# A change to a kernel

A Trainium2 kernel in raw Bass. Each change is traced through the code before it is run; then its result is given, and at the end why.

## The inputs

From the reference program:

~~~python
kernel_name = 'mk_xattn_seq_d1_seqx_r2_8eb94e'
_drawn_inputs = setup_inputs
def setup_inputs(seed: int=0):
    np.random.seed(seed)
    _w = jnp.asarray
    def _rec_inputs():
        import jax
        import jax.numpy as jnp
        _rk = jax.random.key(seed)
        x = -0.000125 + 0.9999 * jax.random.normal(jax.random.fold_in(_rk, 1), (16, 256, 1024), jnp.float32)
        _lenS = 256 - jax.random.randint(jax.random.fold_in(_rk, 7), (16,), 0, max(1, 256 // 4) + 1, jnp.int32)
        _lenS2 = 256 - jax.random.randint(jax.random.fold_in(_rk, 8), (16,), 0, max(1, 256 // 4) + 1, jnp.int32)
        _ctx_1024P = jax.random.normal(jax.random.fold_in(_rk, 11), (16, 16, 512), jnp.float32)
        _ctx_1024c = jax.random.dirichlet(jax.random.fold_in(_rk, 511), 0.3 * jnp.ones((16,), jnp.float32), (16, 256))
        _ctx_1024t = jnp.einsum('bsk,bkd->bsd', _ctx_1024c, _ctx_1024P)
        _ctx_1024t = _ctx_1024t * jax.lax.rsqrt(jnp.mean(jnp.square(_ctx_1024t)) + 1e-12) * 0.953939
        ctx_1024 = 4.13588e-05 + 0.999923 * (_ctx_1024t + 0.3 * jax.random.normal(jax.random.fold_in(_rk, 611), (16, 256, 512), jnp.float32))
        return (x, ctx_1024)
    x, ctx_1024 = _rec_inputs()
    def _L0_xattn_setup():
        import jax, jax.numpy as jnp
        import numpy as np
        EPS = 1e-06
        def _rmsnorm(x, w):
            var = jnp.mean(jnp.square(x), axis=-1, keepdims=True)
            return x * jax.lax.rsqrt(var + EPS) * w
        key = jax.random.key(seed)
        ks = jax.random.split(key, 6)
        B, N, M = (4, 2048, 1024)
        d_model, memory_dim = (1024, 512)
        hidden_states = jax.random.normal(ks[0], (B, N, d_model), dtype=jnp.float32)
        memory = jax.random.normal(ks[1], (B, M, memory_dim), dtype=jnp.float32)
        W_mem = jax.random.normal(ks[2], (d_model, memory_dim), dtype=jnp.float32) / np.sqrt(memory_dim)
        W_gate = jax.random.normal(ks[3], (d_model, 2 * d_model), dtype=jnp.float32) / np.sqrt(2 * d_model)
        b_gate = jax.random.normal(ks[4], (d_model,), dtype=jnp.float32) * 0.01
        norm_w = jnp.ones((d_model,), dtype=jnp.float32)
        return {'hidden_states': hidden_states, 'memory': memory, 'W_mem': W_mem, 'W_gate': W_gate, 'b_gate': b_gate, 'norm_w': norm_w}
    _L0_xattn_all = _L0_xattn_setup()
    _L0_xattn_in = {k: v for k, v in _L0_xattn_all.items() if k in ('W_mem', 'W_gate', 'b_gate', 'norm_w')}
    del _L0_xattn_all
    return {'x': x, 'ctx_1024': ctx_1024, 'L0_xattn_W_mem': _L0_xattn_in['W_mem'], 'L0_xattn_W_gate': _L0_xattn_in['W_gate'], 'L0_xattn_b_gate': _L0_xattn_in['b_gate'], 'L0_xattn_norm_w': _L0_xattn_in['norm_w']}
def setup_inputs(seed=0):
    import zlib
    import numpy as np
    out = dict(_drawn_inputs(seed))
    spreads = {'L0_xattn_norm_w': (1.0, 0.2)}
    factors = {'L0_xattn_b_gate': 50.264}
    for name, (base, spread) in spreads.items():
        noise = np.random.default_rng([zlib.crc32(name.encode()), seed]).standard_normal(out[name].shape)
        drawn = base * np.exp(spread * noise) if base else spread * noise
        out[name] = jnp.asarray(drawn.astype(out[name].dtype))
    for name, factor in factors.items():
        out[name] = (out[name] * factor).astype(out[name].dtype)
    return out
~~~

## The kernel

This version passes the check below. Parts that the changes do not touch are left out, as marked.

~~~python
from contextlib import ExitStack
import concourse.bass as bass
from concourse import mybir
F32 = mybir.dt.float32
F32R = mybir.dt.float32r
ACT = mybir.ActivationFunctionType
ALU = mybir.AluOpType
AX = mybir.AxisListType
PART = 128
BLK = 32
QUADS = PART // BLK
BANK = 512
EPS = 1e-6
def build(nc, x, ctx_in, w_mem, w_gate, b_gate, norm_w, out):
    B, N, D = x.shape
    M, E = ctx_in.shape[1:]
    NB, MB = N // PART, M // PART
    KD, KE = D // PART, E // PART
    HALVES = D // BANK
    DQ, EQ = D // QUADS, E // QUADS
    SCALE = 1.0 / float(D) ** 0.5
    DMA = 16
    with ExitStack() as ctx:
        def sem(name):
            return ctx.enter_context(nc.semaphore(name))
        def const(name, shape, dtype):
            return ctx.enter_context(nc.sbuf_tensor(name, shape, dtype))
        wt_h, wt_l = (const(f"wt_{s}", [PART, KE, D], F32R) for s in "hl")
        k_h, k_l = (const(f"k_{s}", [PART, KE, D], F32R) for s in "hl")
        g1_h = const("g1_h", [PART, KD, D], F32R)
# ... lines 31 to 37 stand in the diff
        def at(name, shape, dtype, mem, kb):
            return nc.alloc_sbuf_tensor_at(name, shape, dtype, offset=nc.lookup_mloc(mem).addr + kb * KB)
        norm = at("norm", [PART, D], F32, norm_mem, 0)
        g1_l = at("g1_l", [PART, KD, D], F32R, g1_l_mem, 0)
        wn_h = at("wn_h", [PART, KD, E], F32R, g1_l_mem, 0)
        wn_l = at("wn_l", [PART, KD, E], F32R, g1_l_mem, 16)
# ... lines 44 to 48 left out
        g2_l = at("g2_l", [PART, 2, 4, DQ], F32R, work, 24)
        ct_h = at("ct_h", [PART, KE, M], F32R, work, 32)
        ct_l = at("ct_l", [PART, KE, M], F32R, work, 36)
        pt_h = at("pt_h", [PART, KD, M], F32R, work, 32)
        pt_l = at("pt_l", [PART, KD, M], F32R, work, 40)
        pt32 = at("pt32", [PART, KD, M], F32, work, 40)
# ... lines 55 to 60 stand in the diff
        gate = at("gate", [PART, D], F32, work, 56)
        stage = at("stage", [PART, D], F32, work, 60)
        turned = at("turned", [PART, D], F32, work, 64)
        ring = [stage] + [at(f"ring{i}", [PART, D], F32, work, 48 + 4 * (i - 1)) for i in range(1, 4)]
        turned_bufs = [turned, at("turned_b", [PART, D], F32, norm_mem, 0),
# ... lines 66 to 68 left out
        meansq, guarded, rstd = stat[:, 8:8 + NB], stat[:, 10:10 + NB], stat[:, 12:12 + NB]
        minus_half, eps = stat[:, 14:15], stat[:, 15:16]
        half_sq = stat[:, 16:16 + HALVES]
        psum = ctx.enter_context(nc.psum_tensor("psum", [PART, 8, BANK], F32))
        def bank(i):
# ... lines 74 to 89 stand in the diff
        cn_high, cn_ready = sem("cn_high"), sem("cn_ready")
        p_mm, p_high, p_ready = sem("p_mm"), sem("p_high"), sem("p_ready")
        p_turned = sem("p_turned")
        pt_high, pt_ready = sem("pt_high"), sem("pt_ready")
# ... lines 94 to 108 stand in the diff
        pos = {item: n for n, item in enumerate(items)}
# ... lines 110 to 122 stand in the diff
            return mat[rows0:rows0 + n_rows, col0:col0 + n_cols].rearrange("(i c) f -> c i f", c=BLK)
        def on_stage(stage_buf, q, i_count):
            return stage_buf[BLK * q:BLK * q + BLK, :].rearrange("c (i f) -> c i f", i=i_count)
        def load_item(sp, n):
            kind, i = items[n]
            buf, done = ring[n % 4], ring_in[n % 4]
            for q in range(QUADS):
                if kind == "wn":
                    r0 = DQ * q + BLK * 2 * i
                    sp.dma_start(buf[BLK * q:BLK * q + BLK, :].rearrange("r (k e) -> r k e", k=2),
                                 w_mem[r0:r0 + 2 * BLK, :].rearrange("(k r) e -> r k e", k=2)).then_inc(done, DMA)
                elif kind in ("g1", "g2"):
                    g, h = g_piece(kind, i)
                    col = (D if kind == "g2" else 0) + DQ * q + PART * h
                    sp.dma_start(on_stage(buf, q, 8), blocks(w_gate, 256 * g, 256, col, PART)).then_inc(done, DMA)
                elif kind == "wt":
                    sp.dma_start(on_stage(buf, q, 8), blocks(w_mem, 256 * i, 256, EQ * q, EQ)).then_inc(done, DMA)
                elif kind == "ct":
                    sp.dma_start(on_stage(buf, q, 8), blocks(ctx_in[0], 0, M, EQ * q, EQ)).then_inc(done, DMA)
                else:
                    sp.dma_start(on_stage(buf, q, 4),
                                 blocks(x[0], PART * i, PART, DQ * q, DQ)).then_inc(done, DMA)
        def g_piece(kind, i):
            return (i // 2, i % 2) if kind == "g2" else (i % 4, i // 4)
        def turn_views(src, dst, i_count):
# ... lines 148 to 153 stand in the diff
            if kind == "wn":
                return (ring[n % 4][:, :].rearrange("p (k e) -> p k e", k=2),
                        wn_h[:, 2 * i:2 * i + 2, :], wn_l[:, 2 * i:2 * i + 2, :])
            if kind == "xt":
                v = src[:, :].rearrange("p (k n) -> p k n", k=KD)
# ... lines 159 to 167 left out
                return v, ct_h[:, :, :], ct_l[:, :, :]
            g, h = g_piece(kind, i)
            return (v, g1_h[:, 4 * h:4 * h + 4, 256 * g:256 * g + 256],
                    g1_l[:, 4 * h:4 * h + 4, 256 * g:256 * g + 256])
        def p_tile(t):
# ... lines 173 to 178 stand in the diff
        BLOCKS_BEFORE = NB * B - 1
        block = ctx.enter_context(nc.Block())
        @block.sync
# ... lines 182 to 241 stand in the diff
                             ).then_inc(out_done[NB - 1], DMA)
            for nb in range(NB):
# ... lines 244 to 255 stand in the diff
                    pool.wait_ge(item_h, n + 1)
                    if item[0] == "g1":
# ... lines 258 to 263 stand in the diff
                    pool.tensor_tensor(guarded[:, nb:nb + 1], meansq[:, nb:nb + 1], eps,
                                       ALU.add).then_inc(guarded_done, 1)
                    pool.wait_ge(guarded_done, done)
                    pool.tensor_tensor(rstd[:, nb:nb + 1], guarded[:, nb:nb + 1], minus_half,
                                       ALU.pow).then_inc(rstd_ready, 1)
# ... lines 269 to 273 left out
            pool.tensor_tensor(half_sq[:, 0:1], half_sq[:, 0:1], eps, ALU.add).then_inc(guarded_done, 1)
            pool.wait_ge(guarded_done, BLOCKS_BEFORE + 1)
            pool.wait_ge(sq_done, BLOCKS_BEFORE + 2)
            pool.tensor_tensor(guarded[:, 1:2], half_sq[:, 0:1], half_sq[:, 1:2], ALU.add).then_inc(guarded_done, 1)
            pool.wait_ge(guarded_done, BLOCKS_BEFORE + 2)
            pool.tensor_tensor(rstd[:, 1:2], guarded[:, 1:2], minus_half, ALU.pow).then_inc(rstd_ready, 1)
        @block.scalar
        def _(act):
            def copy(dst, src):
                return nc.scalar.activation(dst, src, ACT.Copy)
            def item(n):
                kind, i = items[n]
# ... lines 286 to 296 stand in the diff
                     psum[:, 4 * (g % 2):4 * (g % 2) + 4, 0:DQ]).then_inc(k_high, 1)
            for n in range(n_before_k):
                item(n)
                if items[n] in K_PARTS:
                    k_part(K_PARTS[items[n]])
            for i in range(4):
                item(pos["g1", i])
            k_part(3)
            def square(b, nb):
                act.wait_ge(f_ready, 2 * b + nb + 1)
                nc.scalar.activation(turned[:, :], xrow[nb][:, :], ACT.Square, scale=SCALE,
# ... lines 308 to 324 stand in the diff
                                         scale=SCALE, accum_out=rowsum[:, nb:nb + 1]).then_inc(exp_done, 1)
                act.wait_ge(s_mm, b + 1)
# ... lines 327 to 334 stand in the diff
                         bank(6 + i)).then_inc(tt_high, 1)
                if not last:
                    act.wait_ge(xt_used, b + 1)
                    for nb in range(NB):
                        act.wait_ge(xs_moved, 2 * b + nb + 1)
                        copy(xt_h[:, :, PART * nb:PART * nb + PART],
                             turned[:, :].rearrange("p (k n) -> p k n", k=KD)).then_inc(xt_high, 1)
                    act.wait_ge(cs_moved, b + 1)
                    act.wait_ge(m_mm, b + 1)
                    copy(ct_h[:, :, :], turned[:, :].rearrange("p (k n) -> p k n", k=KE)).then_inc(ct_high, 1)
                for nb in range(NB - 1 if last else NB):
                    done = 2 * b + nb + 1
                    act.wait_ge(z_ready, done)
                    nc.scalar.activation(gate[:, :], gate[:, :], ACT.Tanh, scale=0.5).then_inc(tanh_done, 1)
                    if nb == 0:
                        square(b, 0)
# ... lines 351 to 358 left out
            def square_half(half):
                act.wait_ge(f_ready, BLOCKS_BEFORE + half + 1)
# ... lines 361 to 368 left out
        def _(dve):
            def low(dst, src, high):
                return nc.vector.tensor_tensor(dst, src, high.bitcast(F32), ALU.subtract)
            def turn(n):
                kind, i = items[n]
                dve.wait_ge(ring_in[n % 4], ring_count(n))
                before = [m for m in range(n) if items[m][0] != "wn" and turned_buf(m) == turned_buf(n)]
# ... lines 376 to 389 stand in the diff
                low(k_l[:, :, cols], psum[:, 4 * (g % 2):4 * (g % 2) + 4, 0:DQ], k_h[:, :, cols]).then_inc(k_ready, 1)
            turn(0)
            for n in range(n_before_k):
                if n + 1 < n_before_k and items[n + 1][0] != "wn":
                    turn(n + 1)
                if items[n] not in POOL_ITEMS:
                    cut(n)
                if items[n] in K_PARTS:
                    k_part(K_PARTS[items[n]])
            for i in range(4):
                turn(pos["g1", i])
# ... lines 401 to 408 stand in the diff
                                               ALU.mult, ALU.mult).then_inc(row_ready, 1)
            def turn_p(b, mb):
                tile = psum[:, 4 * mb:4 * mb + 2, :].rearrange("p j (k q c) -> p (j k) q c", q=QUADS, c=BLK)
                for qm in range(QUADS):
                    col = PART * mb + BLK * qm
                    for q in range(QUADS):
# ... lines 415 to 444 stand in the diff
                nc.vector.tensor_scalar(negmax, rowmax, -SCALE, None, ALU.mult).then_inc(negmax_done, 1)
                dve.wait_ge(exp_done, 2 * b + 2)
                nc.vector.reciprocal(rowinv, rowsum).then_inc(inv_done, 1)
                dve.wait_ge(inv_done, b + 1)
# ... lines 449 to 469 stand in the diff
                for i in range(2):
                    dve.wait_ge(tt_high, 2 * b + i + 1)
                    rows = slice(2 * i, 2 * i + 2)
                    low(ctt_l[:, rows, :].rearrange("p j n -> p (j n)"), bank(6 + i),
                        ctt_h[:, rows, :].rearrange("p j n -> p (j n)")).then_inc(tt_ready, 1)
                if not last:
                    for nb in range(NB):
                        if nb == 1:
                            dve.wait_ge(xt_ready, 2 * b + 1)
                            turn_x(1)
                        dve.wait_ge(xt_high, 2 * b + nb + 1)
                        cols = slice(PART * nb, PART * nb + PART)
                        low(xt_l[:, :, cols], turned[:, :].rearrange("p (k n) -> p k n", k=KD),
# ... lines 483 to 489 stand in the diff
                        ct_h[:, :, :]).then_inc(ct_ready, 1)
                if first:
                    dve.wait_ge(consts_in, 2 * DMA)
                for nb in range(NB - 1 if last else NB):
                    done = 2 * b + nb + 1
                    dve.wait_ge(gate_mm, done)
                    if nb == 1:
                        dve.wait_ge(f_ready, done - 1)
                    nc.vector.tensor_tensor(gate[:, :], psum[:, 2 * nb:2 * nb + 2, :].rearrange("p h c -> p (h c)"),
                                            bias[:, :], ALU.add).then_inc(z_ready, 1)
                    if nb == 1:
                        scale_rows(b, 0)
                    dve.wait_ge(tanh_done, done)
# ... lines 503 to 512 stand in the diff
            batch(B - 1, False, True)
            nb = NB - 1
            def add_bias(half):
                dve.wait_ge(gate_mm, BLOCKS_BEFORE + half + 1)
                nc.vector.tensor_tensor(stage[:, HALF[half]], bank(2 * nb + half), bias[:, HALF[half]],
                                        ALU.add).then_inc(z_ready, 1)
            def gated_sum(half):
                count = BLOCKS_BEFORE + half + 1
                dve.wait_ge(tanh_done, count)
                nc.vector.scalar_tensor_tensor(stage[:, HALF[half]], stage[:, HALF[half]], 1.0,
                                               bank(4 + 2 * nb + half), ALU.add, ALU.mult).then_inc(gm_ready, 1)
                dve.wait_ge(gm_ready, count)
                dve.wait_ge(xrow_in[nb], DMA * B)
                nc.vector.scalar_tensor_tensor(xrow[nb][:, HALF[half]], stage[:, HALF[half]], 0.5,
                                               xrow[nb][:, HALF[half]], ALU.mult, ALU.add).then_inc(f_ready, 1)
            dve.wait_ge(cn_ready, B)
# ... lines 529 to 533 left out
            dve.wait_ge(rstd_ready, NB * B)
            for half in range(HALVES):
                nc.vector.scalar_tensor_tensor(xrow[nb][:, HALF[half]], xrow[nb][:, HALF[half]], rstd[:, nb:nb + 1],
                                               norm[:, HALF[half]], ALU.mult, ALU.mult).then_inc(row_ready, 1)
        @block.tensor
        def _(pe):
            def product(tiles, pairs, start=True, stop=True):
                last = [None] * len(tiles)
                for i, ((ah, al), moving) in enumerate(pairs):
# ... lines 543 to 545 left out
                    for t, (tile, (mh, ml)) in enumerate(zip(tiles, moving)):
                        last[t] = nc.tensor.matmul(tile, al, mh, start=False, stop=stop and i == len(pairs) - 1)
                return last
            for g in range(4):
                if g >= 2:
# ... lines 551 to 559 stand in the diff
                            cols = slice(PART * e, PART * e + PART)
                            last = product([psum[:, 4 * (g % 2) + e, 0:DQ]],
                                           [((wn_h[:, kd, cols], wn_l[:, kd, cols]),
                                             [(g2_h[:, h, n, :], g2_l[:, h, n, :])])],
                                           start=kd == 0, stop=kd == KD - 1)
                    last[0].then_inc(g2_used, 1)
            def batch(b, first, last_batch):
                if first:
                    pe.wait_ge(*is_cut(pos["ct", 0]))
                else:
                    pe.wait_ge(ct_ready, b)
                for mb in range(MB):
                    if first:
                        pe.wait_ge(k_ready, 3 + mb)
                    elif mb == 0:
                        pe.wait_ge(z_ready, 2 * b - 1)
                    else:
                        pe.wait_ge(gm_ready, 2 * b - 1)
                    rows = slice(PART * mb, PART * mb + PART)
                    tiles = [bank(p_tile(2 * mb + j)[2]) for j in range(2)]
                    for last in product(tiles, [((ct_h[:, k, rows], ct_l[:, k, rows]),
                                                 [(wt_h[:, k, cols], wt_l[:, k, cols]) for cols in HALF])
                                                for k in range(KE)]):
                        last.then_inc(p_mm, 1)
                def gate_x(nb, k0, k1):
                    rows = slice(PART * nb, PART * nb + PART)
                    return product([bank(2 * nb), bank(2 * nb + 1)],
                                   [((xt_h[:, k, rows], xt_l[:, k, rows]),
                                     [(g1_h[:, k, cols], g1_l[:, k, cols]) for cols in HALF])
                                    for k in range(k0, k1)], start=k0 == 0, stop=False)[-1]
                if first:
                    for i in range(4):
                        pe.wait_ge(*is_cut(pos["g1", i]))
                    pe.wait_ge(*is_cut(pos["xt", 1]))
                else:
                    pe.wait_ge(xt_ready, 2 * b)
                    pe.wait_ge(z_ready, 2 * b)
                gate_x(1, 0, 4)
                if first:
                    for i in range(4, 8):
# ... lines 600 to 629 stand in the diff
                    last = product([bank(6 + j // 2)[:, N * (j % 2):N * (j % 2) + N]],
                                   [((ctt_h[:, j, PART * mb:PART * mb + PART], ctt_l[:, j, PART * mb:PART * mb + PART]),
                                     [(at_h[:, mb, :], at_l[:, mb, :])]) for mb in range(MB)])
                    if j % 2:
                        last[0].then_inc(tt_mm, 1)
                def memory(nb):
# ... lines 636 to 638 left out
                    return product([bank(4 + 2 * nb), bank(5 + 2 * nb)],
                                   [((at_h[:, mb, rows], at_l[:, mb, rows]),
                                     [(p_natural(p_h, mb, half), p_natural(p_l, mb, half)) for half in range(HALVES)])
                                    for mb in range(MB)])[-1]
                def gate_m(nb, halves):
                    rows = slice(PART * nb, PART * nb + PART)
                    return product([bank(2 * nb + half) for half in halves],
# ... lines 646 to 651 stand in the diff
                    gate_m(0, (0, 1)).then_inc(gate_mm, 1)
                    gate_m(1, (0, 1)).then_inc(gate_mm, 1)
                else:
                    pe.wait_ge(tt_ready, 2 * b + 2)
# ... lines 656 to 678 left out
~~~

## The check

Each version is built for the chip and then run in the instruction-level simulator with its race detector on. The run must end, and the outputs must be finite and agree with the reference within bounds. A version can fail by a data race, a semaphore race, a deadlock, NaN or inf, wrong values, a read of memory that it has not written, or a refusal by the build. The simulator fills memory that was never written with NaN and refuses most reads of bytes that still belong to an earlier tile. The race detector takes semaphore waits and drains, with what follows from them, as order. Queue order serves between TensorE's matmuls and transposes, except in the row-tile case below; on another engine it does not order a compute instruction's write after an earlier compute instruction's read, whatever the distance. It also counts as data races, when nothing orders them, two engines on one PSUM bank and 32-partition quadrant, reads included; two matmuls from different row tiles of one tiling mode into one bank and quadrant; and two Pool instructions in which different Q7 cores both read or both write the same 16 partitions, the cores being counted from each operand's start partition. A wait on an engine's compute instruction covers its earlier compute instructions. Most reads of SBUF or PSUM bytes last written under another tensor's name are refused, padding included.

## Change 1, to the kernel above

~~~diff
--- before.py
+++ after.py
@@ -31,7 +31,6 @@
         g1_l_mem = const("g1_l_mem", [PART, KD * D], F32)
         bias = const("bias", [PART, D], F32)
         norm_mem = const("norm_mem", [PART, D], F32)
-        ident = const("ident", [PART, PART], F32)
         stat = const("stat", [PART, 32], F32)
         KB = 1024
         work = const("work", [PART, 68 * KB // 4], F32)
@@ -55,6 +54,7 @@
         prob = at("prob", [PART, NB, M], F32, work, 32)
         at_h = at("at_h", [PART, MB, N], F32R, work, 34)
         at_l = at("at_l", [PART, MB, N], F32R, work, 36)
+        at32 = at("at32", [PART, MB, N], F32, work, 36)
         ctt_h = at("ctt_h", [PART, KE, MB * PART], F32R, work, 40)
         ctt_l = at("ctt_l", [PART, KE, MB * PART], F32R, work, 44)
         xrow = [at(f"xrow{i}", [PART, D], F32, work, 48 + 4 * i) for i in range(NB)]
@@ -74,16 +74,18 @@
             return psum[:, i, :]
         ring_in = [sem(f"ring{i}_in") for i in range(4)]
         consts_in = sem("consts_in")
-        xs_in, cs_in, cn_in = sem("xs_in"), sem("cs_in"), sem("cn_in")
+        xs_in = [sem(f"xs{i}_in") for i in range(NB)]
+        cs_in, cn_in = sem("cs_in"), sem("cn_in")
         xrow_in = [sem(f"xrow{i}_in") for i in range(NB)]
         out_done = [sem(f"out{i}_done") for i in range(NB)]
-        ident_done = sem("ident_done")
+        consts_done = sem("consts_done")
         item_turned = sem("item_turned")
         item_h = sem("item_h")
         item_low = sem("item_low")
         item_low_pool = sem("item_low_pool")
         k_high, k_ready = sem("k_high"), sem("k_ready")
         g2_used = sem("g2_used")
+        half_turned, half_h, half_low = sem("half_turned"), sem("half_h"), sem("half_low")
         xs_moved, cs_moved = sem("xs_moved"), sem("cs_moved")
         xt_high, xt_ready, xt_used = sem("xt_high"), sem("xt_ready"), sem("xt_used")
         ct_high, ct_ready = sem("ct_high"), sem("ct_ready")
@@ -94,15 +96,15 @@
         s_mm = sem("s_mm")
         max_done, negmax_done = sem("max_done"), sem("negmax_done")
         exp_done, inv_done, prob_ready = sem("exp_done"), sem("inv_done"), sem("prob_ready")
-        at_mm, at_high, at_ready = sem("at_mm"), sem("at_high"), sem("at_ready")
+        at_turned, at_high, at_ready = sem("at_turned"), sem("at_high"), sem("at_ready")
         tt_mm, tt_high, tt_ready = sem("tt_mm"), sem("tt_high"), sem("tt_ready")
         m_mm, gate_mm = sem("m_mm"), sem("gate_mm")
         z_ready, tanh_done, gm_ready, f_ready = sem("z_ready"), sem("tanh_done"), sem("gm_ready"), sem("f_ready")
         sq_done, guarded_done, rstd_ready, row_ready = (sem("sq_done"), sem("guarded_done"), sem("rstd_ready"),
                                                        sem("row_ready"))
-        items = [("g2", 0), ("wn", 0), ("wn", 1), ("wn", 2), ("g2", 1), ("wn", 3)]
+        items = [("g2", 0), ("wn", 0), ("wn", 1), ("g2", 1), ("wn", 2), ("wn", 3)]
         for i in range(4):
-            items += [("wt", i), ("g2", i + 2)]
+            items += [("g2", i + 2), ("wt", i)]
         items += [("ct", 0), ("g2", 6), ("xt", 0), ("g2", 7), ("xt", 1)]
         n_before_k = len(items)
         items += [("g1", i) for i in range(8)]
@@ -110,13 +112,13 @@
         K_PARTS = {("g2", 2 * g + 3): g for g in range(3)}
         def turned_count(n):
             return sum(kind != "wn" for kind, _ in items[:n + 1])
-        POOL_ITEMS = {("wn", i) for i in range(1, 4)} | {("wt", i) for i in range(4)} | {("g1", i) for i in (1, 3, 5, 7)}
+        POOL_ITEMS = {("wn", i) for i in (2, 3)} | {("wt", i) for i in range(4)} | {("g1", i) for i in (1, 3, 4, 5)}
         def is_cut(n):
             by_pool = items[n] in POOL_ITEMS
             count = sum((item in POOL_ITEMS) == by_pool for item in items[:n + 1])
             return (item_low_pool if by_pool else item_low), count
         def turned_buf(n):
-            return (n - pos["g1", 4]) % 2 if n >= pos["g1", 4] else (turned_count(n) - turned_count(pos["g1", 0])) % 4
+            return turned_count(n) % 4
         def ring_count(n):
             return DMA * QUADS * (n // 4 + 1)
         def blocks(mat, rows0, n_rows, col0, n_cols):
@@ -148,6 +150,11 @@
             k = D // (i_count * BLK)
             return (src[:, :].rearrange("p (i k r) -> p k i r", i=i_count, k=k),
                     dst[:, :].rearrange("p (k i c) -> p k i c", k=k, i=i_count))
+        def halves(n, *views):
+            if n > 1:
+                return [(False, views)]
+            k = views[0].shape[1] // 2
+            return [(True, [v[:, :k] for v in views]), (False, [v[:, k:] for v in views])]
         def item_parts(n):
             kind, i = items[n]
             src = turned_bufs[turned_buf(n)]
@@ -173,6 +180,9 @@
             return t // 2, t % 2, (0, 1, 4, 5)[t]
         def p_cols(buf, mb, j):
             return buf[:, mb, BANK * j:BANK * j + BANK]
+        PT_PARTS = [(0, slice(0, KD)), (1, slice(0, KD // 2)), (1, slice(KD // 2, KD))]
+        def pt_part(buf, mb, chunks):
+            return buf[:, chunks, PART * mb:PART * mb + PART]
         def p_natural(buf, mb, half):
             return buf[:, mb, :].rearrange("p (k q r) -> p q k r", k=KD, q=QUADS)[:, 2 * half:2 * half + 2]
         HALF = [slice(BANK * half, BANK * half + BANK) for half in range(HALVES)]
@@ -182,60 +192,69 @@
         def _(sp):
             for n in range(4):
                 load_item(sp, n)
-            sp.dma_start(bias[:, :], b_gate.rearrange("(a d) -> a d", a=1).to_broadcast((PART, D))
-                         ).then_inc(consts_in, DMA)
             for n in range(4, len(items)):
                 if items[n - 4][0] == "wn":
                     sp.wait_ge(*is_cut(n - 4))
                 else:
                     sp.wait_ge(item_turned, turned_count(n - 4))
                 load_item(sp, n)
+            sp.dma_start(bias[:, :], b_gate.rearrange("(a d) -> a d", a=1).to_broadcast((PART, D))
+                         ).then_inc(consts_in, DMA)
             def load_c_rows(b, first):
                 if first:
                     sp.wait_ge(item_turned, turned_count(24))
                 else:
-                    sp.wait_ge(cs_moved, b)
+                    sp.wait_ge(xs_moved, 2 * b)
                 sp.dma_start(stage[:, :].rearrange("p (m e) -> p m e", m=MB),
                              ctx_in[bass.ds(b, 1)].rearrange("a (m p) e -> p (a m) e", p=PART)).then_inc(cn_in, DMA)
-            def load_x_rows(b, first):
+            def rows_of(array, b, nb):
+                return array[bass.ds(b, 1), PART * nb:PART * nb + PART, :].rearrange("a p d -> p (a d)")
+            def load_x_rows(b, nb):
+                sp.dma_start(xrow[nb][:, :], rows_of(x, b, nb)).then_inc(xrow_in[nb], DMA)
+            def store_rows(b, nb):
+                sp.wait_ge(row_ready, 2 * b + nb + 1)
+                sp.dma_start(rows_of(out, b, nb), xrow[nb][:, :]).then_inc(out_done[nb], DMA)
+            def batch(b, first):
                 for nb in range(NB):
-                    if first:
+                    if nb == 1:
+                        sp.wait_ge(cn_ready, b)
+                    elif first:
                         sp.wait_ge(item_turned, turned_count(len(items) - 1))
                     else:
-                        sp.wait_ge(out_done[nb], DMA * b)
-                    sp.dma_start(xrow[nb][:, :],
-                                 x[bass.ds(b, 1), PART * nb:PART * nb + PART, :].rearrange("a p d -> p (a d)")
-                                 ).then_inc(xrow_in[nb], DMA)
-            def store_rows(b, n_blocks=NB):
-                for nb in range(n_blocks):
-                    sp.wait_ge(row_ready, 2 * b + nb + 1)
-                    sp.dma_start(out[bass.ds(b, 1), PART * nb:PART * nb + PART, :].rearrange("a p d -> p (a d)"),
-                                 xrow[nb][:, :]).then_inc(out_done[nb], DMA)
-            for n in (-2, -1):
-                sp.wait_ge(*is_cut(len(items) + n))
+                        sp.wait_ge(f_ready, 2 * (b - 1))
+                    for q in range(QUADS):
+                        sp.dma_start(on_stage((gate, stage)[nb], q, 4),
+                                     x[bass.ds(b, 1), PART * nb:PART * nb + PART, DQ * q:DQ * q + DQ].rearrange(
+                                         "a (i c) f -> c (a i) f", c=BLK)).then_inc(xs_in[nb], DMA)
+                if not first:
+                    store_rows(b - 2, 1)
+                sp.wait_ge(xs_moved, 2 * b - 1)
+                for q in range(QUADS):
+                    sp.dma_start(on_stage(gate, q, 8),
+                                 ctx_in[bass.ds(b, 1), :, EQ * q:EQ * q + EQ].rearrange(
+                                     "a (i c) f -> c (a i) f", c=BLK)).then_inc(cs_in, DMA)
+                if not first:
+                    sp.wait_ge(out_done[1], DMA * (b - 1))
+                load_c_rows(b, False)
+                store_rows(b - 1, 0)
+                if not first:
+                    load_x_rows(b - 1, 1)
+                sp.wait_ge(out_done[0], DMA * b)
+                load_x_rows(b, 0)
+            sp.wait_ge(*is_cut(pos["g1", 5]))
             sp.dma_start(norm[:, :], norm_w.rearrange("(a d) -> a d", a=1).to_broadcast((PART, D))
                          ).then_inc(consts_in, DMA)
             load_c_rows(0, True)
-            load_x_rows(0, True)
-            with sp.Fori(1, B) as b:
-                for nb in range(NB):
-                    if nb == 0:
-                        sp.wait_ge(cn_ready, b)
-                    else:
-                        sp.wait_ge(xs_moved, 2 * b - 1)
-                    for q in range(QUADS):
-                        sp.dma_start(on_stage(stage, q, 4),
-                                     x[bass.ds(b, 1), PART * nb:PART * nb + PART, DQ * q:DQ * q + DQ].rearrange(
-                                         "a (i c) f -> c (a i) f", c=BLK)).then_inc(xs_in, DMA)
-                sp.wait_ge(xs_moved, 2 * b)
-                for q in range(QUADS):
-                    sp.dma_start(on_stage(stage, q, 8),
-                                 ctx_in[bass.ds(b, 1), :, EQ * q:EQ * q + EQ].rearrange(
-                                     "a (i c) f -> c (a i) f", c=BLK)).then_inc(cs_in, DMA)
-                load_c_rows(b, False)
-                store_rows(b - 1)
-                load_x_rows(b, False)
-            store_rows(B - 1, NB - 1)
+            sp.wait_ge(item_turned, turned_count(len(items) - 1))
+            for nb in range(NB):
+                load_x_rows(0, nb)
+            batch(1, True)
+            with sp.Fori(2, B) as b:
+                batch(b, False)
+            store_rows(B - 2, 1)
+            sp.wait_ge(out_done[1], DMA * (B - 1))
+            load_x_rows(B - 1, 1)
+            store_rows(B - 1, 0)
             for half in range(HALVES):
                 sp.wait_ge(row_ready, BLOCKS_BEFORE + half + 1)
                 sp.dma_start(out[B - 1, N - PART:N, HALF[half]], xrow[NB - 1][:, HALF[half]]
@@ -244,12 +263,9 @@
                 sp.wait_ge(out_done[nb], DMA * (B + nb * (HALVES - 1)))
         @block.gpsimd
         def _(pool):
-            pool.memset(ident[:, :], 0.0).then_inc(ident_done, 1)
-            pool.memset(minus_half, -0.5).then_inc(ident_done, 1)
-            pool.memset(eps, EPS).then_inc(ident_done, 1)
-            pool.wait_ge(ident_done, 3)
-            pool.affine_select(out=ident[:, :], in_=ident[:, :], compare_op=ALU.not_equal, fill=1.0, base=0,
-                               pattern=[[-1, PART]], channel_multiplier=1).then_inc(ident_done, 1)
+            pool.memset(minus_half, -0.5).then_inc(consts_done, 1)
+            pool.memset(eps, EPS).then_inc(consts_done, 1)
+            pool.wait_ge(consts_done, 2)
             for n, item in enumerate(items):
                 if item in POOL_ITEMS:
                     src, high, lo = item_parts(n)
@@ -258,6 +274,11 @@
                         pool.wait_ge(g2_used, 8)
                     pool.tensor_tensor(lo, src, high.bitcast(F32), ALU.subtract).then_inc(item_low_pool, 1)
             def batch(b, n_blocks=NB):
+                pool.wait_ge(cn_high, b + 1)
+                pool.tensor_tensor(ctt_l[:, :, :].rearrange("p j (m c) -> p j m c", m=MB),
+                                   stage[:, :].rearrange("p (m j c) -> p j m c", m=MB, j=KE),
+                                   ctt_h[:, :, :].rearrange("p j (m c) -> p j m c", m=MB).bitcast(F32),
+                                   ALU.subtract).then_inc(cn_ready, 1)
                 for nb in range(n_blocks):
                     done = 2 * b + nb + 1
                     pool.wait_ge(sq_done, done)
@@ -286,11 +307,14 @@
                 src, high, _ = item_parts(n)
                 if kind == "wn":
                     act.wait_ge(ring_in[n % 4], ring_count(n))
-                else:
+                elif n > 1:
                     act.wait_ge(item_turned, turned_count(n))
                 if kind == "g2" and i >= 2:
                     act.wait_ge(g2_used, i - 1)
-                copy(high, src).then_inc(item_h, 1)
+                for is_half, (high_part, src_part) in halves(n, high, src):
+                    if n == 0:
+                        act.wait_ge(half_turned if is_half else item_turned, 1)
+                    copy(high_part, src_part).then_inc(half_h if is_half else item_h, 1)
             def k_part(g):
                 act.wait_ge(g2_used, 2 * g + 2)
                 copy(k_h[:, :, DQ * g:DQ * g + DQ],
@@ -308,17 +332,17 @@
                                      accum_out=meansq[:, nb:nb + 1]).then_inc(sq_done, 1)
             def batch(b, first, last):
                 for t in range(4):
-                    if t == 2 and not first:
-                        square(b - 1, 1)
                     mb, j, bk = p_tile(t)
                     act.wait_ge(p_mm, 4 * b + t + 1)
                     copy(p_cols(p_h, mb, j), bank(bk)).then_inc(p_high, 1)
-                    if first and t % 2:
-                        for i in (4, 5) if t == 1 else (6, 7):
+                    if first and t == 1:
+                        for i in range(4, 8):
                             item(pos["g1", i])
-                act.wait_ge(p_turned, 2 * b + 2)
-                for j in range(2):
-                    copy(pt_h[:, 4 * j:4 * j + 4, :], pt32[:, 4 * j:4 * j + 4, :]).then_inc(pt_high, 1)
+                for mb, chunks in PT_PARTS:
+                    act.wait_ge(p_turned, 2 * b + mb + 1)
+                    copy(pt_part(pt_h, mb, chunks), pt_part(pt32, mb, chunks)).then_inc(pt_high, 1)
+                if not first:
+                    square(b - 1, 1)
                 act.wait_ge(negmax_done, b + 1)
                 for nb in range(NB):
                     nc.scalar.activation(prob[:, nb, :], psum[:, 6 + nb, 0:M], ACT.Exp, bias=negmax[:, nb:nb + 1],
@@ -327,8 +351,8 @@
                 act.wait_ge(cn_in, DMA * (b + 1))
                 copy(ctt_h[:, :, :].rearrange("p j (m c) -> p j m c", m=MB),
                      stage[:, :].rearrange("p (m j c) -> p j m c", m=MB, j=KE)).then_inc(cn_high, 1)
-                act.wait_ge(at_mm, b + 1)
-                copy(at_h[:, :, :].rearrange("p m n -> p (m n)"), bank(4)).then_inc(at_high, 1)
+                act.wait_ge(at_turned, b + 1)
+                copy(at_h[:, :, :], at32[:, :, :]).then_inc(at_high, 1)
                 for i in range(2):
                     act.wait_ge(tt_mm, 2 * b + i + 1)
                     copy(ctt_h[:, 2 * i:2 * i + 2, :].rearrange("p j n -> p (j n)"),
@@ -376,14 +400,16 @@
                 if before:
                     dve.wait_ge(*is_cut(before[-1]))
                 src, dst = turn_views(ring[n % 4], turned_bufs[turned_buf(n)], 4 if kind == "xt" else 8)
-                nc.vector.transpose(dst, src).then_inc(item_turned, 1)
+                for is_half, (dst_part, src_part) in halves(n, dst, src):
+                    nc.vector.transpose(dst_part, src_part).then_inc(half_turned if is_half else item_turned, 1)
             def cut(n):
                 kind, i = items[n]
                 src, high, lo = item_parts(n)
-                dve.wait_ge(item_h, n + 1)
                 if kind == "g1":
                     dve.wait_ge(g2_used, 8)
-                low(lo, src, high).then_inc(item_low, 1)
+                for is_half, (lo_part, src_part, high_part) in halves(n, lo, src, high):
+                    dve.wait_ge(half_h if is_half else item_h, n + 1)
+                    low(lo_part, src_part, high_part).then_inc(half_low if is_half else item_low, 1)
             def k_part(g):
                 dve.wait_ge(k_high, g + 1)
                 cols = slice(DQ * g, DQ * g + DQ)
@@ -401,8 +427,6 @@
             cut(pos["g1", 0])
             k_part(3)
             cut(pos["g1", 2])
-            turn(pos["g1", 4])
-            turn(pos["g1", 5])
             def scale_rows(b, nb):
                 dve.wait_ge(rstd_ready, 2 * b + nb + 1)
                 nc.vector.scalar_tensor_tensor(xrow[nb][:, :], xrow[nb][:, :], rstd[:, nb:nb + 1], norm[:, :],
@@ -415,30 +439,46 @@
                         last = nc.vector.transpose(pt32[BLK * q:BLK * q + BLK, :, col:col + BLK],
                                                    tile[BLK * qm:BLK * qm + BLK, :, q, :])
                 last.then_inc(p_turned, 1)
+            def turn_a():
+                for qn in range(QUADS):
+                    for q in range(QUADS):
+                        last = nc.vector.transpose(
+                            at32.rearrange("p m (n q c) -> p n m q c", q=QUADS, c=BLK)[BLK * q:BLK * q + BLK, :, :, qn, :],
+                            prob.rearrange("p n (m q c) -> p n m q c", q=QUADS, c=BLK)[BLK * qn:BLK * qn + BLK, :, :, q, :])
+                last.then_inc(at_turned, 1)
+            def add_rows(b, nb):
+                dve.wait_ge(gm_ready, 2 * b + nb + 1)
+                dve.wait_ge(xrow_in[nb], DMA * (b + 1))
+                nc.vector.scalar_tensor_tensor(xrow[nb][:, :], gate[:, :], 0.5, xrow[nb][:, :],
+                                               ALU.mult, ALU.add).then_inc(f_ready, 1)
             def cut_p(b, mb):
                 for t in (2 * mb, 2 * mb + 1):
                     j, bk = p_tile(t)[1:]
                     low(p_cols(p_l, mb, j), bank(bk), p_cols(p_h, mb, j)).then_inc(p_ready, 1)
+            def cut_pt(b, part):
+                mb, chunks = PT_PARTS[part]
+                dve.wait_ge(pt_high, len(PT_PARTS) * b + part + 1)
+                low(pt_part(pt_l, mb, chunks), pt_part(pt32, mb, chunks), pt_part(pt_h, mb, chunks)
+                    ).then_inc(pt_ready, 1)
             def batch(b, first, last):
                 if first:
-                    cut(pos["g1", 4])
-                    turn(pos["g1", 6])
-                    turn(pos["g1", 7])
+                    for i in range(4):
+                        turn(pos["g1", 4 + i])
                     cut(pos["g1", 6])
-                    for i in range(4):
+                    cut(pos["g1", 7])
+                    for i in (2, 3, 6, 7):
                         dve.wait_ge(*is_cut(pos["g1", i]))
-                for mb in range(MB):
-                    dve.wait_ge(p_high, 4 * b + 2 * mb + 2)
-                    turn_p(b, mb)
-                    if mb == 0:
-                        cut_p(b, 0)
+                dve.wait_ge(p_high, 4 * b + 2)
+                turn_p(b, 0)
+                cut_p(b, 0)
+                cut_pt(b, 0)
+                dve.wait_ge(p_high, 4 * b + 4)
+                turn_p(b, 1)
+                cut_pt(b, 1)
+                cut_pt(b, 2)
+                cut_p(b, 1)
                 if not first:
-                    scale_rows(b - 1, 1)
-                for j in range(2):
-                    dve.wait_ge(pt_high, 2 * b + j + 1)
-                    k = slice(4 * j, 4 * j + 4)
-                    low(pt_l[:, k, :], pt32[:, k, :], pt_h[:, k, :]).then_inc(pt_ready, 1)
-                cut_p(b, 1)
+                    add_rows(b - 1, 1)
                 dve.wait_ge(s_mm, b + 1)
                 nc.vector.tensor_reduce(rowmax, psum[:, 6:8, 0:M], AX.X, ALU.max).then_inc(max_done, 1)
                 dve.wait_ge(max_done, b + 1)
@@ -449,21 +489,19 @@
                 for nb in range(NB):
                     nc.vector.tensor_scalar(prob[:, nb, :], prob[:, nb, :], rowinv[:, nb:nb + 1], None,
                                             ALU.mult).then_inc(prob_ready, 1)
-                dve.wait_ge(cn_high, b + 1)
-                low(ctt_l[:, :, :].rearrange("p j (m c) -> p j m c", m=MB),
-                    stage[:, :].rearrange("p (m j c) -> p j m c", m=MB, j=KE),
-                    ctt_h[:, :, :].rearrange("p j (m c) -> p j m c", m=MB)).then_inc(cn_ready, 1)
+                dve.wait_ge(prob_ready, 2 * b + 2)
+                turn_a()
                 dve.wait_ge(at_high, b + 1)
-                low(at_l[:, :, :].rearrange("p m n -> p (m n)"), bank(4),
-                    at_h[:, :, :].rearrange("p m n -> p (m n)")).then_inc(at_ready, 1)
+                low(at_l[:, :, :], at32[:, :, :], at_h[:, :, :]).then_inc(at_ready, 1)
+                if not first:
+                    scale_rows(b - 1, 1)
                 def turn_x(nb):
-                    dve.wait_ge(xs_in, DMA * QUADS * (2 * b + nb + 1))
-                    src, dst = turn_views(stage, turned, 4)
+                    dve.wait_ge(xs_in[nb], DMA * QUADS * (b + 1))
+                    src, dst = turn_views((gate, stage)[nb], turned, 4)
                     nc.vector.transpose(dst, src).then_inc(xs_moved, 1)
                 if not last:
                     if first:
-                        for n in (-2, -1):
-                            dve.wait_ge(*is_cut(len(items) + n))
+                        dve.wait_ge(*is_cut(pos["g1", 4]))
                     else:
                         dve.wait_ge(ct_ready, b)
                     turn_x(0)
@@ -483,7 +521,7 @@
                             xt_h[:, :, cols]).then_inc(xt_ready, 1)
                     dve.wait_ge(xt_ready, 2 * b + 2)
                     dve.wait_ge(cs_in, DMA * QUADS * (b + 1))
-                    src, dst = turn_views(stage, turned, 8)
+                    src, dst = turn_views(gate, turned, 8)
                     nc.vector.transpose(dst, src).then_inc(cs_moved, 1)
                     dve.wait_ge(ct_high, b + 1)
                     low(ct_l[:, :, :], turned[:, :].rearrange("p (k n) -> p k n", k=KE),
@@ -503,10 +541,8 @@
                     nc.vector.scalar_tensor_tensor(
                         gate[:, :], gate[:, :], 1.0, psum[:, 4 + 2 * nb:6 + 2 * nb, :].rearrange("p h c -> p (h c)"),
                         ALU.add, ALU.mult).then_inc(gm_ready, 1)
-                    dve.wait_ge(gm_ready, done)
-                    dve.wait_ge(xrow_in[nb], DMA * (b + 1))
-                    nc.vector.scalar_tensor_tensor(xrow[nb][:, :], gate[:, :], 0.5, xrow[nb][:, :],
-                                                   ALU.mult, ALU.add).then_inc(f_ready, 1)
+                    if nb == 0:
+                        add_rows(b, 0)
             batch(0, True, False)
             with dve.Fori(1, B - 1) as b:
                 batch(b, False, False)
@@ -551,9 +587,12 @@
                     pe.wait_ge(k_ready, g - 1)
                 for h in range(2):
                     for n in range(4):
-                        if n == 0:
+                        first_piece = g == 0 and h == 0
+                        if n == (1 if first_piece else 0):
                             pe.wait_ge(*is_cut(pos["g2", 2 * g + h]))
-                        if g == 0 and n % 2 == 0:
+                        if first_piece and n == 0:
+                            pe.wait_ge(half_low, 2)
+                        elif g == 0 and (n % 2 == 0 or n == 1 and first_piece):
                             pe.wait_ge(*is_cut(pos["wn", (4 * h + n) // 2]))
                         kd = 4 * h + n
                         for e in range(KE):
@@ -600,30 +639,20 @@
                         pe.wait_ge(*is_cut(pos["g1", i]))
                 gate_x(1, 4, KD)
                 pe.wait_ge(p_ready, 4 * b + 2)
-                c1, c2, c3 = (5, 7, KD) if first else (3, 6, KD)
-                gate_x(0, 0, c1)
+                before_s = 4 if first else 2
+                gate_x(0, 0, before_s)
                 if not first:
                     pe.wait_ge(gm_ready, 2 * b)
                 for k in range(KD):
                     if k % 4 == 0:
-                        pe.wait_ge(pt_ready, 2 * b + k // 4 + 1)
+                        pe.wait_ge(pt_ready, len(PT_PARTS) * b + k // 4 + 2)
                     for nb in range(NB):
                         rows = slice(PART * nb, PART * nb + PART)
                         last = product([psum[:, 6 + nb, 0:M]],
                                        [((xt_h[:, k, rows], xt_l[:, k, rows]), [(pt_h[:, k, :], pt_l[:, k, :])])],
                                        start=k == 0, stop=k == KD - 1)
                 last[0].then_inc(s_mm, 1)
-                gate_x(0, c1, c2)
-                pe.wait_ge(prob_ready, 2 * b + 2)
-                pe.wait_ge(p_ready, 4 * b + 4)
-                if first:
-                    pe.wait_ge(ident_done, 4)
-                for mb in range(MB):
-                    for nb in range(NB):
-                        last = nc.tensor.transpose(bank(4)[:, N * mb + PART * nb:N * mb + PART * nb + PART],
-                                                   prob[:, nb, PART * mb:PART * mb + PART], ident[:, :])
-                last.then_inc(at_mm, 1)
-                gate_x(0, c2, c3).then_inc(xt_used, 1)
+                gate_x(0, before_s, KD).then_inc(xt_used, 1)
                 pe.wait_ge(cn_ready, b + 1)
                 pe.wait_ge(at_ready, b + 1)
                 for j in range(KE):
@@ -646,6 +675,7 @@
                                    [((ctt_h[:, j, rows], ctt_l[:, j, rows]),
                                      [(k_h[:, j, HALF[half]], k_l[:, j, HALF[half]]) for half in halves])
                                     for j in range(KE)], start=False)[-1]
+                pe.wait_ge(p_ready, 4 * b + 4)
                 memory(0)
                 if not last_batch:
                     memory(1).then_inc(m_mm, 1)
~~~

### Trace

1. Hunks in order.
- `ident` goes; `at32` is added at work 36, the bytes of `at_l`.
- Semaphores: `xs_in` becomes one per row block; `half_*`, `consts_done` and `at_turned` appear; `ident_done` and `at_mm` go.
- `items`, `POOL_ITEMS` and `turned_buf` change; `halves` splits items 0 and 1; `PT_PARTS` is added.
- SP: bias loads later; x block 0 and ct stage in `gate`, block 1 and c rows in `stage`; `xrow[1]` of batch b-1 loads in SP batch b.
- Pool: no ident; it now makes the ctt low part.
- ACT: half items, three pt parts, a later `square(b-1,1)`, `at_h` from SBUF.
- DVE: `turn_a`, `add_rows`, `cut_pt`, moved `scale_rows`.
- PE: a finer first wait, no transposes, `p_ready` before `memory(0)`.

2. Item order. It is g2 0, wn0, wn1, g2 1, wn2, wn3, then (g2 i+2, wt i) four times, ct, g2 6, xt0, g2 7, xt1, so g1 0 is n=19. Does the swap of wt and g2 block? ACT on g2 3 (n=8) waits `g2_used` 2, which needs wn2 and wn3 cut by Pool; their `item_h` counts 5 and 6 come earlier on ACT. g2 6 waits `g2_used` 5; PE at g=2 needs `k_ready` 1, which DVE makes after g2 3. Nothing points backward.

3. Does PE still have an order after Pool's cut of wt3? PE waits ct and `k_ready` 3+mb, not wt. Turned counts: wt3 is 10 and g2 7 is 14, the same buffer, so `turn` of g2 7 waits `is_cut` of wt3. `k_part(2)`, which gives `k_ready` 3, follows on DVE. Closed through that chain.

4. Halves. For n=0 the transpose splits k=4 into 2+2; ACT waits `half_turned` 1, then `item_turned` 1. `half_h` reaches 1 for g2 0 and 2 for wn0; DVE waits n+1 and raises `half_low` to 1, then 2. PE at piece 0 waits `half_low` 2 and reads kd 0 and g2 row 0, both in first halves. At n=1 it waits both whole items, at n=2 wn1. Partial slices such as `v[:, :k]` have the same form as the indexing in `p_natural`. Closed.

5. Turned buffers. g1 0 has count 16, so g1 0..7 take 0,1,2,3,0,1,2,3. Two buffers' addresses are left out. If they lie under pt32, as the wait list suggests, DVE waits for g1 2, 3, 6 and 7 before `turn_p`, exactly the users of buffers 2 and 3. Buffer 0 (`turned`) is last cut at g1 4, which `turn_x(0)` waits for; buffer 1 (norm) at g1 5, which the norm load waits for. Pool cuts wn2, wn3, wt0-3, g1 1, 3, 4, 5 in item order, and DVE cuts the rest in order, so the counts match.

6. First-batch cycle? DVE turns g1 4..7, then cuts 6 and 7, waiting `item_h`. ACT reaches those after p tile 1, which needs `k_ready` 3, already given. Turns 5 and 7 need Pool cuts of g1 1 and 3, whose high parts ACT made earlier. No cycle.

7. pt. Part 0 covers mb 0; parts 1 and 2 cover halves of mb 1. `pt_l` overwrites columns 0:128 before `turn_p(b,1)` writes 128:256 as pt32: disjoint bytes, so ACT reads only bytes written as pt32. `pt_h` overlaps ct, but ACT has passed `p_mm` 4b+4 before the first part. `pt_ready` for k=0 is 3b+2 (both row groups, chunks 0-3), for k=4 3b+3. DVE waits `pt_high` 3b+1 before `turn_p(b,1)`, and ACT gives it needing only `p_turned` 2b+1 and PE's p products. Closed.

8. PSUM. `turn_p(b,0)` and `cut_p(b,0)` read banks 0-1 after `p_high` 4b+2; ACT is then on 4-5. DVE reads 4-5 after `p_high` 4b+4. PE rewrites 0-1 after `p_ready` 4b+2 and 4-5 in `memory(0)` after the added `p_ready` 4b+4. tt products use banks 6-7 after `at_ready`, which follows both exps. No conflict.

9. `turn_a`. The views give `at32[32q+r, m, 128n+32qn+c] = prob[32qn+c, n, 128m+32q+r]`, the right transpose from 32×32 blocks, which is what the Trainium skill says VectorE transposes. Input and output have shape [32, 2, 2, 32]. It waits `prob_ready` 2b+2; the old pt_h bytes at 36 are free after `s_mm`. ACT reads after `at_turned`; `at_l` replaces at32 after `at_high`; PE reads only `at_l`. `.rearrange` is called on the tensor itself, where the other printed on-chip views index first; only a small API doubt remains.

10. Pool's ctt low. It waits `cn_high` b+1, which ACT gives after `cn_in` and `s_mm`, so stage is loaded and pt_l is read. Operands are SBUF, as the Trainium skill requires, since Pool has no PSUM access. Does Pool stall? In batch b-1 it waits `sq_done` 2b, from `square(b-1,1)`, which ACT issues before the exps and `cn_high` of batch b. That square needs `add_rows(b-1,1)`, which sits before DVE's `s_mm` wait. No loop.

11. `gate`. Batch 1: x block 0 enters after all turns, which frees ring3. Middle trip b=5: SP waits `f_ready` 8, from `add_rows(3,1)`, gate's last reader. DVE batch 4 waits `xs_in[0]` 320 and turns; SP waits `xs_moved` 9 before ct overwrites gate. DVE's bias write follows `ct_high`, which follows `cs_moved`. In the last batch no DMA enters gate; the write follows `exp_done`, which follows `square(14,1)` and so `f_ready` 30. Closed.

12. `stage`. x block 1 waits `cn_ready` b, covering Pool and, through `cn_high`, ACT. c rows wait `xs_moved` 2b. The closing stage write waits `cn_ready` B.

13. `xrow[1]`. x(0,1) loads at start. SP b=2 stores (0,1) at `row_ready` 2, waits `out_done[1]` 16, loads (1,1); DVE batch 2 waits `xrow_in[1]` 32. The last SP trip, b=15, loads (14,1) for count 240, which DVE batch 15 awaits. After the loop (14,1) is stored, `out_done[1]` reaches 240, and (15,1) loads for 256. Deadlock? SP batch b before that load needs `row_ready` 2b-1 and `xs_moved` 2b, both from DVE batch b-1. x(b,0) loads count b+1, matching `add_rows(b,0)`. The final `out_done` is 16·16 and 16·17, as waited.

14. `turned` as scratch: `square(b-1,1)` writes it on ACT before the exps; DVE rewrites it in `turn_x(0)` after `exp_done` and `rstd_ready` 2b. `rstd` column 1 is next written only after `f_ready` of the following block, which DVE gives after the moved `scale_rows`.

15. Small checks. `consts_in` 32 still needs both loads. Each staging buffer's semaphore gets the next DMAs only after its earlier wait is passed. `xt_used` still follows the last `gate_x` read directly. Semaphores grow by a handful.

16. Weighing. No fault was found. The riskiest new access is the DMA into `gate` while DVE still uses it for the previous row block; `sp.wait_ge(f_ready, 2 * (b - 1))` closes it. The remaining doubts are the left-out buffer addresses and the handle's `rearrange`. The forecast is a pass.

Verdict before the run: it passes the check (chance of passing: 87 in 100).

### Result

The version passed the check.

## Why change 1 passed

A near version failed with a data race:

~~~text
RaceCondition: Single-core race (core 0)
WRITE(norm_49) without proper synchronization with prior op READ(turned_b_78) which is Pool instruction #17, but this WRITE is only synchronized with Pool instructions through #15. The current op is SDMA packets on HWDGE queue of SP (qSPDynamicHW) engines 0,1,2,3,4,5,6,7,8,9,10,11,12,13,14,15 (#109 on engine 0).
Prior Instruction I-398 :  PL TensorTensor wait:S[g2_used]>=8 out=[dt.float32r@g1_l_50_set+4352:[[8192, 128], [1024, 4], [1, 256]]] in=[dt.float32@turned_b_78_set:[[1024, 128], [1, 1024]], dt.float32@g1_h_set+4352:[[8192, 128], [1024, 4], [1, 256]]] op=AluOpType.subtract  update:S[item_low_pool]++1
[cut]
~~~

From that version to this one:

~~~diff
--- before.py
+++ after.py
@@ -242,9 +242,9 @@
                 sp.wait_ge(out_done[0], DMA * b)
                 load_x_rows(b, 0)
-            for n in (-2, -1):
-                sp.wait_ge(*is_cut(len(items) + n))
+            sp.wait_ge(*is_cut(pos["g1", 5]))
             sp.dma_start(norm[:, :], norm_w.rearrange("(a d) -> a d", a=1).to_broadcast((PART, D))
                          ).then_inc(consts_in, DMA)
             load_c_rows(0, True)
+            sp.wait_ge(item_turned, turned_count(len(items) - 1))
             for nb in range(NB):
                 load_x_rows(0, nb)
@@ -502,6 +502,5 @@
                 if not last:
                     if first:
-                        for n in (-2, -1):
-                            dve.wait_ge(*is_cut(len(items) + n))
+                        dve.wait_ge(*is_cut(pos["g1", 4]))
                     else:
                         dve.wait_ge(ct_ready, b)
~~~

The near version broke at the `norm` load. `norm` and `turned_b` are both placed at `norm_mem`, offset 0, and after the change `turned_buf` gives buffer 1, among the g1 items, to g1 1 and g1 5 alone (before, g1 7 had it too), both cut by Pool under the new `POOL_ITEMS`. The passing version waits with `sp.wait_ge(*is_cut(pos["g1", 5]))` before the DMA, so it waits for the last Pool reader.

The near version waited for the last two items, g1 6 and g1 7. In the new set these are DVE items, so the waits were on `item_low`, which says nothing of g1 5. The message names this: the write to `norm_49` was unordered with Pool #17, reading `turned_b_78`, and ordered only through #15. Its output offset 4352 is 4·1024 + 256, chunk 4 and column 256, which is g1 5.

Since the g1 5 wait no longer covers the turns of g1 6 and g1 7, which read ring 1 and ring 2, the bytes of `xrow`, the same hunk adds `sp.wait_ge(item_turned, turned_count(len(items) - 1))` before `load_x_rows(0, nb)`. What happens without that line is not run. The remaining differing line makes DVE wait for g1 4, the last Pool reader of buffer 0 (`turned`), before `turn_x(0)`; the message does not name that pair, and no run shows that line alone.

The deciding rule, from the check, is that only semaphore waits and drains, with what follows from them, order different engines.

On a chip. No chip run of this version is shown, and a pass in the simulator leaves that open.

The trace in hindsight. The forecast was right. Step 5 decided it: it recounted the buffers and tied the `norm` load to g1 5, the pair in the near message. Step 16 called the `gate` DMA riskiest; the near run failed at `norm` instead.

Step 7 is false in "needing only `p_turned` 2b+1 and PE's p products": in the first batch ACT also does g1 4 to g1 7 before that copy. DVE turns them earlier, so the conclusion stands. Recounts of 8, 9, 30, 240, 256 and 320 hold.

The trace did not take up the added `item_turned` wait before `load_x_rows(0, nb)` by name. Step 5 rested on left-out addresses for buffers 2 and 3. The pass settles the `at32.rearrange` doubt of step 9 for this build.

To carry over. When items move between engines or buffers, recompute which engine is the last reader of each shared buffer, and check that waits written by list position still name that reader's semaphore before a DMA overwrites the bytes.
